# A change to a kernel

A Trainium2 kernel in raw Bass. Each change is traced through the code before it is run; then its result is given, and at the end why.

## The inputs

From the reference program:

~~~python
kernel_name = 'mk_macaron_d1_jaxref_r8_b293f8'
~~~

The reference program's inputs, by name, type and shape:

~~~text
L0_attn_x: float32 [2, 2048, 128]
L0_attn_rope_cos: float32 [508, 4]
L0_attn_rope_sin: float32 [508, 4]
L0_attn_wq: float32 [128, 128]
L0_attn_wk: float32 [128, 128]
L0_attn_wv: float32 [128, 128]
L0_attn_wo: float32 [128, 128]
L0_attn_q_norm_w: float32 [8]
L0_attn_k_norm_w: float32 [8]
L0_ffn_gate_w: float32 [8, 128]
L0_ffn_w_gate: float32 [8, 128, 176]
L0_ffn_w_up: float32 [8, 128, 176]
L0_ffn_w_down: float32 [8, 176, 128]
L0_ffn_sw_gate: float32 [128, 176]
L0_ffn_sw_up: float32 [128, 176]
L0_ffn_sw_down: float32 [176, 128]
L0_ffn_shared_gate_w: float32 [1, 128]
~~~

## The kernel

This version passes the check below. Parts that the changes do not touch are left out, as marked.

~~~python
from contextlib import ExitStack
import concourse.bass as bass
from concourse import mybir
F32 = mybir.dt.float32
F32R = mybir.dt.float32r
BF16 = mybir.dt.bfloat16
ALU = mybir.AluOpType
ACT = mybir.ActivationFunctionType
AX = mybir.AxisListType
P = 128
D = 128
BATCH, SEQ = 2, 2048
T = BATCH * SEQ
NT = T // P
BLK = 512
NB = T // BLK
TPB = BLK // P
BPS = SEQ // BLK
E = 8
I = 176
R = (E + 1) * I
CH = -(-R // P)
TAIL = R - (CH - 1) * P
TAIL_UP = P // 2
assert 0 < TAIL <= TAIL_UP and E * I <= (CH - 1) * P
HEADS, HD = 16, 8
HD1 = HD + 1
BH = BATCH * HEADS
PATCH = 508
KT = SEQ // P
LN_EPS, RMS_EPS = 1e-5, 1e-6
# ... lines 32 to 37 stand in the diff
KR = len(PAIRS) * HD
MR = 3
MROW = KR
KS = KR + MR
HALF = P // 2
assert KS <= HALF
HI, LO = 0, 1
PASSES = [(HI, HI), (HI, LO), (LO, HI)]
def flat(a):
    return a[:] if len(a.shape) == 2 else a[:].rearrange("p c d -> p (c d)")
def prime(eng, *sems):
    for s in sems:
        eng.sem_inc(s, PRIME)
def build(nc, x_in, rope_cos, rope_sin, wq, wk, wv, wo, q_norm_w, k_norm_w, gate_w, w_gate, w_up,
# ... lines 52 to 54 left out
    out_dram = out.rearrange("b (n p) d -> p (b n) d", p=P)
    q_rows = nc.dram_tensor("q_rows", (BH, HD, 3, SEQ), BF16).ap()
    k_rows = nc.dram_tensor("k_rows", (BH, HD, 3, SEQ), BF16).ap()
    sum_rows = nc.dram_tensor("sum_rows", (BH, HD1, SEQ), F32).ap()
    comb_rows = [nc.dram_tensor("comb_rows" + tag, (E + 1, T), F32).ap() for tag in ("1", "3")]
    nc.disable_value_cache = True
    with ExitStack() as ctx:
        def sb(name, shape, dt=F32):
            return ctx.enter_context(nc.sbuf_tensor(name, shape, dt))
        def sem(name):
            return ctx.enter_context(nc.semaphore(name))
        ps = ctx.enter_context(nc.psum_tensor("ps", [P, 8, BLK], F32))
        x = sb("x", [P, NT, D])
        stats = sb("stats", [P, NT, 6])
# ... lines 69 to 75 stand in the diff
        head_mean = sb("head_mean", [P, HEADS])
        swap = sb("swap", [P, P])
        rank = sb("rank", [P, E])
        gateT = [sb("gateT" + part, [P, P], F32R) for part in ("_hi", "_lo")]
        wqT = [sb("wqT" + part, [P, D], F32R) for part in ("_hi", "_lo")]
        wkT = [sb("wkT" + part, [P, D], F32R) for part in ("_hi", "_lo")]
        wvT = [sb("wvT" + part, [P, D], F32R) for part in ("_hi", "_lo")]
        woT = sb("woT", [P, D])
        norm_w = sb("norm_w", [P, 2])
        rope = sb("rope", [P, 2, BLK])
        logits = sb("logits", [P, NT, E + 1])
        v = sb("v", [P, BATCH, HEADS, KT, HD])
        combT = v[0:E + 1].rearrange("p b h t d -> p (b h t d)")
        q_head = [sb(f"q_head{i}", [P, SEQ], BF16) for i in range(BUFS)]
        k_head = [sb(f"k_head{i}", [P, SEQ], BF16) for i in range(BUFS)]
# ... lines 91 to 106 stand in the diff
        qk_stored = [sem(f"qk_stored{i}") for i in range(2)]
        qkv_phase(nc, sem, ps, xnT, (wqT, wkT, wvT), norm_w, head_mean, swap, rope, ident, v,
                  q_rows, k_rows, q_head, k_head, qk_loaded, qk_stored)
        with ExitStack() as sums_ctx:
            def kept(name, shape, dt=F32):
                return sums_ctx.enter_context(nc.sbuf_tensor("at_" + name, shape, dt))
            sums_stored = sem("sums_stored")
            o_loaded = [sem(f"o_loaded{b}") for b in range(BATCH)]
            o = kept("o", [P, BPS, BLK])
            den = kept("den", [P, BLK])
            inv = kept("inv", [P, BLK])
            late = Late(sem, kept, ps, x, stats, xnT, ident, gateT, logits, rank, combT, comb_rows[1], woT,
                        block_rows, sum_rows, o, den, inv, o_loaded)
# ... lines 120 to 126 stand in the diff
    consts = sem("ld_consts")
    filled = sem("ld_filled")
    turned = sem("ld_turned")
    copied = sem("ld_copied")
    lows = sem("ld_lows")
    with ExitStack() as tmp:
        def tb(name, shape, dt=F32):
            return tmp.enter_context(nc.sbuf_tensor(name, shape, dt))
        raw = tb("ld_raw", [P, 4, D])
# ... lines 136 to 144 left out
        def _(sp):
            sp.dma_start(ident[:], g["c_ident"]).then_inc(consts, 16)
            for i, w in enumerate(("wq", "wk", "wv", "wo")):
                sp.dma_start(raw[:, i, :], g[w]).then_inc(consts, 16)
# ... lines 149 to 160 left out
            w_loaded, loaded = g["w_loaded"], g["loaded"]
            for i, (routed, shared) in enumerate((("w_gate", "sw_gate"), ("w_up", "sw_up"))):
                sp.dma_start(raw_w[i][:, 0:E * I].rearrange("h (e i) -> h e i", e=E),
                               g[routed].rearrange("e h i -> h e i")).then_inc(w_loaded[i], 16)
                sp.dma_start(raw_w[i][:, E * I:R], g[shared]).then_inc(w_loaded[i], 16)
            tail_up = (CH - 1) * P + TAIL_UP
# ... lines 167 to 173 stand in the diff
            sp.dma_start(down[0:I - P, full + 1, :], g["sw_down"][P:I, :]).then_inc(w_loaded[2], 16)
            sp.dma_start(g["block_rows"][:], g["c_block_rows"]).then_inc(loaded, 16)
            sp.dma_start(g["head_mean"][:], g["c_head_mean"]).then_inc(loaded, 16)
            sp.dma_start(g["swap"][:], g["c_swap"]).then_inc(loaded, 16)
            sp.dma_start(g["rank"][:], g["c_rank"]).then_inc(loaded, 16)
            sp.wait_ge(consts, 16 * 15)
# ... lines 180 to 190 left out
        def _(pe):
            pe.wait_ge(consts, 16 * 15)
            for i in range(4):
                pe.transpose(ps[:, i, 0:D], raw[:, i, :], ident[:]).then_inc(turned, 1)
            pe.transpose(ps[:, 4, 0:E + 1], raw_gate[:], ident[0:E + 1, 0:E + 1]).then_inc(turned, 1)
            pe.matmul(ps[:, 5, 0:2], dim_rows[:], raw_nw[:], start=True, stop=True).then_inc(turned, 1)
            for i in range(2):
                for n in range(TPB):
                    last = pe.transpose(ps[0:HD // 2, 6 + i, n * P:(n + 1) * P], raw_rope[:, i, n, :], ident[:])
                last.then_inc(turned, 1)
            pe.wait_ge(lows, 4)
            for i in range(2):
                pe.wait_ge(copied, 7 + i)
                pe.matmul(ps[:, i, :], pair_rows[:, i, :], ropeT[:, i, :], start=True, stop=True).then_inc(turned, 1)
        @block.vector
        def _(dve):
# ... lines 207 to 221 left out
            dve.wait_ge(turned, 6)
# ... lines 223 to 240 left out
def norm_phase(nc, sem, tag, ps, x, stats, xnT, ident, gateT=None, logits=None,
               weights=(), late=None):
# ... lines 243 to 246 left out
    turned = sem(tag + "_turned")
    rounded = sem(tag + "_rounded")
# ... lines 249 to 252 left out
    kept = sem(tag + "_kept")
    TURNED, SCORED, BACK, BANKS = 0, 3, 5, 3
    NE = E + 1
    with ExitStack() as tmp:
        def tb(name, shape):
            return tmp.enter_context(nc.sbuf_tensor(f"{tag}_{name}", shape, F32))
# ... lines 259 to 267 left out
        xn = tb("xn", [P, 2, TPB, D])
# ... lines 269 to 271 left out
        def _(dve):
# ... lines 273 to 285 left out
            def low(b):
                dve.wait_ge(rounded, b + 1)
                cols = slice(b * BLK, (b + 1) * BLK)
                dve.tensor_tensor(xnT[LO][:, cols], ps[:, TURNED + b % BANKS, :], xnT[HI][:, cols].bitcast(F32),
                                  ALU.subtract).then_inc(rest, 1)
            for b in range(NB):
                if b >= 2:
                    dve.wait_ge(turned, b - 1)
# ... lines 294 to 302 left out
        def _(pe):
            def route(b):
                pe.wait_ge(rest, b + 1)
                if b >= 2:
                    pe.wait_ge(scored_kept, b - 1)
                for n, (wp, xp) in enumerate(PASSES):
                    last = pe.matmul(ps[:, SCORED + b % 2, :], gateT[wp][:], xnT[xp][:, b * BLK:(b + 1) * BLK],
                                     start=(n == 0), stop=(n == len(PASSES) - 1))
                last.then_inc(scored, 1)
            def turn_back(b):
                pe.wait_ge(scored_kept, b + 1)
                if b >= 2:
                    pe.wait_ge(kept, b - 1)
                for j in range(TPB):
                    last = pe.transpose(ps[:, BACK + b % 2, j * NE:(j + 1) * NE], scoresT[:, b % 2, j * P:(j + 1) * P],
                                        ident[0:NE, 0:NE])
                last.then_inc(back, 1)
            for b in range(NB + 4):
                if b < NB:
# ... lines 322 to 326 left out
                    last.then_inc(turned, 1)
# ... lines 328 to 332 left out
        def _(act):
            act.wait_ge(step, 7)
            act.activation(std[:], var[:], ACT.Sqrt).then_inc(rooted, 1)
            for b in range(NB + 4):
                if b < NB:
                    act.wait_ge(turned, b + 1)
                    act.activation(xnT[HI][:, b * BLK:(b + 1) * BLK], ps[:, TURNED + b % BANKS, :], ACT.Copy).then_inc(rounded, 1)
                if gateT is not None and 2 <= b < NB + 2:
                    n = b - 2
                    act.wait_ge(scored, n + 1)
# ... lines 343 to 350 stand in the diff
                    n = b - 4
                    act.wait_ge(back, n + 1)
                    act.activation(logits[:, n * TPB:(n + 1) * TPB, :],
                                   ps[:, BACK + n % 2, 0:TPB * NE].rearrange("p (n e) -> p n e", e=NE),
                                   ACT.Copy).then_inc(kept, 1)
        @block.gpsimd
        def _(pool):
            for i, (raw, parts, _, _) in enumerate(weights):
                pool.wait_ge(w_rounded, i + 1)
                for c in range(0, CH * P, W_PIECE):
                    cols = slice(c, c + W_PIECE)
# ... lines 362 to 368 left out
def routing_phase(nc, sem, tag, ps, logits, rank, ident, combT, comb_rows, comb_stored):
# ... lines 370 to 373 left out
    turned = sem(tag + "_turned")
    kept = [sem(f"{tag}_kept{i}") for i in range(2)]
    NE = E + 1
    BANKS = 4
    with ExitStack() as tmp:
        def tb(name, shape, dt=F32):
            return tmp.enter_context(nc.sbuf_tensor(f"{tag}_{name}", shape, dt))
# ... lines 381 to 384 left out
        first = tb("first", [P, NT, E])
# ... lines 386 to 393 left out
        def _(dve):
# ... lines 395 to 401 left out
            dve.tensor_tensor(ex[:], lg, wide(top[:, 0, :]), ALU.subtract).then_inc(shifted, 1)
# ... lines 403 to 424 left out
            for b in range(1, NB, 2):
                dve.wait_ge(turned, b + 1)
                dve.tensor_copy(combT[:, b * BLK:(b + 1) * BLK],
                                ps[0:NE, b % BANKS, :]).then_inc(kept[1], 1)
        @block.scalar
        def _(act):
# ... lines 431 to 433 left out
            for b in range(0, NB, 2):
                act.wait_ge(turned, b + 1)
                act.activation(combT[:, b * BLK:(b + 1) * BLK],
                               ps[0:NE, b % BANKS, :], ACT.Copy).then_inc(kept[0], 1)
        @block.tensor
        def _(pe):
            pe.wait_ge(split, 1)
            for b in range(NB):
                if b >= BANKS:
                    pe.wait_ge(kept[b % 2], (b - BANKS) // 2 + 1)
                for j in range(TPB):
                    last = pe.transpose(ps[0:NE, b % BANKS, j * P:(j + 1) * P], comb[:, b * TPB + j, :], ident[:])
                last.then_inc(turned, 1)
        @block.sync
        def _(sp):
            for n in range(NB // 2):
                cols = slice(2 * n * BLK, 2 * (n + 1) * BLK)
# ... lines 451 to 470 stand in the diff
        cuts = [0] + [r for r in range(1, rows[c]) if (c * P + r) % I == 0] + [rows[c]]
        pieces.append([(a, b, (c * P + a) // I) for a, b in zip(cuts, cuts[1:])])
    def cw_count(n):
        return 16 * sum(len(pieces[m % CH]) for m in range(n % CW, n + 1, CW))
    with ExitStack() as tmp:
        def tb(name, shape, dt=F32):
            return tmp.enter_context(nc.sbuf_tensor(f"{tag}_{name}", shape, dt))
# ... lines 478 to 607 stand in the diff
                blk, c = divmod(n, CH)
                for a, b, expert in pieces[c]:
                    row = comb_rows[expert:expert + 1, blk * BLK:(blk + 1) * BLK]
                    sp.dma_start(cw[a:b, n % CW, :], row.broadcast_to([b - a, BLK])).then_inc(cw_loaded[n % CW], 16)
            def store(blk):
                sp.wait_ge(added, blk + 1 + PRIME)
                sp.dma_start(out_dram[:, blk * TPB:(blk + 1) * TPB, :],
                             x[:, blk * TPB:(blk + 1) * TPB, :]).then_inc(stored, 16)
# ... lines 616 to 625 stand in the diff
                    beside.store_comb(sp, 1)
                    sp.wait_ge(comb_stored, 16 * 2)
                load(n)
                if out_dram is not None and n >= 2 * CH - 1 and n % CH == CH - 1:
                    store(n // CH - 1)
            if out_dram is not None:
                store(NB - 1)
            if out_dram is not None:
                sp.wait_ge(stored, 16 * NB)
def qkv_phase(nc, sem, ps, xnT, weights, norm_w, head_mean, swap, rope, ident, v, q_rows, k_rows,
# ... lines 636 to 657 left out
    ORDER = turned_blocks + [n for n in range(NB) if n not in turned_blocks]
# ... lines 659 to 665 left out
    with ExitStack() as tmp:
        def tb(name, shape, dt=F32):
            return tmp.enter_context(nc.sbuf_tensor("qk_" + name, shape, dt))
# ... lines 669 to 675 left out
        parts = tb("parts", [P, 2, 2, 3, BLK], BF16)
        block = tmp.enter_context(nc.Block())
        @block.tensor
        def _(pe):
            def project(m):
                cols = ORDER[m] * BLK
                for i in range(2):
                    if m >= 2:
                        pe.wait_ge(normed, 2 * (m - 2) + i + 1)
                    for n, (wp, xp) in enumerate(PASSES):
                        last = pe.matmul(ps[:, QK + 2 * (m % 2) + i, :], weights[i][wp][:], xnT[xp][:, cols:cols + BLK],
                                         start=(n == 0), stop=(n == len(PASSES) - 1))
                    last.then_inc(projected, 1)
            def project_v(m):
                if m >= 1:
                    pe.wait_ge(v_kept, m)
                for j in range(TPB):
                    tokens = slice(ORDER[m] * BLK + j * P, ORDER[m] * BLK + (j + 1) * P)
# ... lines 694 to 697 left out
            def mean(m):
                if m >= 1:
                    pe.wait_ge(rooted, m)
                for i in range(2):
                    pe.wait_ge(squared, 2 * m + i + 1)
                    for j in range(TPB):
                        at = (i * TPB + j) * HEADS
# ... lines 705 to 775 left out
        def _(dve):
            def split(m):
                par = m % 2
# ... lines 779 to 786 left out
            for m in range(NB):
                par = m % 2
# ... lines 789 to 834 left out
def load_head(sp, q, k, q_rows, k_rows, loaded):
    for base in (HALF, 0):
        for part in range(3):
            first = PAIRS.index((part, 0))
            times = 3 - part
            rows = slice(base + first * HD, base + (first + times) * HD)
# ... lines 841 to 843 left out
SUM_DMAS = BPS
ROWS_OF_BATCH = HEADS * BPS
def load_sums(sp, b, sum_rows, o, den, loaded):
    heads = sum_rows[b * HEADS:(b + 1) * HEADS]
    sp.dma_start(den[b * ROWS_OF_BATCH:(b + 1) * ROWS_OF_BATCH, :],
                 heads[:, HD, :].rearrange("h (n t) -> h n t", n=BPS)).then_inc(loaded, 16)
    for n in range(BPS):
        sp.dma_start(o[:, n, :], heads[:, 0:HD, n * BLK:(n + 1) * BLK]).then_inc(loaded, 16)
def attention_phase(nc, sem, kept, ps, v, identb, q, k, vals, q_rows, k_rows, qk_loaded, qk_stored,
# ... lines 853 to 857 left out
    AHEAD, LAG = 2, 9
    TURNS = BH - AHEAD
    SRING = 3
    MRING = 2
    VSTEPS = 4
# ... lines 863 to 881 left out
    def entry(h, g, c, last=False):
        return 1 + h * ENTRIES + g * CHUNKS + c + (1 if g > TURN_MAXIMA and not last else 0)
    def bank(i, g, c, last=False):
# ... lines 885 to 887 left out
    with ExitStack() as tmp:
# ... lines 889 to 895 left out
        prob = tmp.enter_context(nc.sbuf_tensor("at_prob", [P, PROBS, CHUNKS, BLK], F32))
        block = tmp.enter_context(nc.Block())
        S, M, O = 0, SRING, SRING + 2 * MRING
        @block.gpsimd
        def _(pool):
# ... lines 901 to 903 left out
            def split(h, i):
                at = h * VSTEPS
# ... lines 906 to 935 left out
        def _(sp):
# ... lines 937 to 944 left out
            def turn(h, i):
                place_maxima(h + 1, (i + 1) % BUFS)
                sp.wait_ge(weighed, (h + 1) * KT + PRIME)
                load_head(sp, q[i], k[i], q_rows[h + BUFS], k_rows[h + BUFS], qk_loaded[i])
                store_sums(h)
# ... lines 950 to 970 left out
        def _(act):
# ... lines 972 to 986 left out
            def turn(h, i, last=False):
# ... lines 988 to 1006 left out
        def _(pe):
            def maxima(h, i, j):
# ... lines 1009 to 1011 left out
                at = M + 2 * (j // 2 % MRING) + j % 2
# ... lines 1013 to 1028 left out
            def weigh(h, i, g, half, last=False):
# ... lines 1030 to 1039 left out
            def turn(h, i, loads=None, last=False):
# ... lines 1041 to 1082 left out
        def _(dve):
            def reduce(h, i, j):
                dve.wait_ge(max_scored, h * PAIRS_OF_HEAD + j + 1)
                at = M + 2 * (j % MRING)
                dve.tensor_reduce(mx[i][:, j // 2, j % 2:j % 2 + 1], ps[:, at:at + 2, :].rearrange("p a t -> p (a t)"),
                                  AX.X, ALU.max).then_inc(max_reduced, 1)
            def turn(h, i, last=False):
                for j in range(2, PAIRS_OF_HEAD):
                    reduce(h, i, j)
                if not last:
                    for j in range(2):
                        reduce(h + 1, (i + 1) % BUFS, j)
                dve.wait_ge(max_reduced, (h + 1) * PAIRS_OF_HEAD)
                if not (isinstance(h, int) and h < BUFS):
                    dve.wait_ge(max_split, (h - BUFS + 1) * VSTEPS)
                dve.tensor_reduce(neg[i][:], mx[i][:], AX.X, ALU.max, negate=True).then_inc(max_found, 1)
# ... lines 1099 to 1107 left out
            dve.wait_ge(values_placed, BH)
# ... lines 1109 to 1112 left out
class Late:
    def __init__(self, sem, kept, ps, x, stats, xnT, ident, gateT, logits, rank, combT, comb_rows, woT,
                 block_rows, sum_rows, o, den, inv, o_loaded):
        self.ps, self.x, self.stats, self.xnT, self.ident = ps, x, stats, xnT, ident
        self.gateT, self.logits, self.rank, self.combT, self.comb_rows = gateT, logits, rank, combT, comb_rows
# ... lines 1118 to 1123 left out
        self.added = sem("lt_added")
# ... lines 1125 to 1127 left out
        self.turned = sem("lt_turned")
        self.high = sem("lt_high")
        self.low = sem("lt_low")
# ... lines 1131 to 1133 left out
        self.logits_kept = sem("lt_logits_kept")
        self.chained = sem("lt_chained")
        self.shifted = sem("lt_shifted")
        self.exped = sem("lt_exped")
        self.split = sem("lt_split")
        self.comb_turned = sem("lt_comb_turned")
        self.comb_kept = sem("lt_comb_kept")
        self.comb_stored = sem("lt_comb_stored")
# ... lines 1142 to 1148 stand in the diff
        self.top = kept("top", [P, 6, NH])
        self.comb = kept("comb", [P, NH, E + 1])
        self.count = 0
    def tiles(self, b):
        return slice(b * NT // BATCH, (b + 1) * NT // BATCH)
    def load_sums(self, sp, b):
        load_sums(sp, b, self.sum_rows, self.o, self.den, self.o_loaded[b])
    def invert(self, dve, b):
        rows = rows_of(b * BPS)
        dve.wait_ge(self.o_loaded[b], 16 * (1 + BPS))
        dve.reciprocal(self.inv[rows, :], self.den[rows, :]).then_inc(self.inverted, 1)
    def spread_out(self, pe, blk, bank, ring):
        pe.wait_ge(self.inverted, blk // BPS + 1)
        if blk >= ring:
            pe.wait_ge(self.divided, blk - ring + 1)
        pe.matmul(self.ps[:, bank, :], self.block_rows[rows_of(blk), blk, :], self.inv[rows_of(blk), :],
                  start=True, stop=True).then_inc(self.spread, 1)
    def divide(self, dve, blk, bank):
        dve.wait_ge(self.spread, blk + 1)
        if blk >= 2:
            dve.wait_ge(self.projected, blk - 1)
        dve.tensor_tensor(self.oT[:, blk % 2, :], self.o[:, blk % BPS, :], self.ps[:, bank, :],
                          ALU.mult).then_inc(self.divided, 1)
    def project(self, pe, blk, bank, ring):
        pe.wait_ge(self.divided, blk + 1)
        if blk >= ring:
            pe.wait_ge(self.added, blk - ring + 1)
        for j in range(TPB):
            last = pe.matmul(self.ps[:, bank, j * D:(j + 1) * D], self.oT[:, blk % 2, j * P:(j + 1) * P], self.woT[:],
                             start=True, stop=True)
        last.then_inc(self.projected, 1)
    def add(self, dve, blk, bank):
        dve.wait_ge(self.projected, blk + 1)
        tiles = self.x[:, blk * TPB:(blk + 1) * TPB, :].rearrange("p n d -> p (n d)")
        dve.tensor_tensor(tiles, self.ps[:, bank, :], tiles, ALU.add).then_inc(self.added, 1)
        dve.wait_ge(self.added, blk + 1)
        for j in range(blk * TPB, (blk + 1) * TPB):
            last = dve.bn_stats(self.stats[:, j, :], self.x[:, j, :])
        last.then_inc(self.step, 1)
    def vary(self, dve, b):
# ... lines 1189 to 1191 left out
        at = b * (BPS + 7) + BPS
        dve.wait_ge(self.step, at)
        dve.tensor_tensor(total, even[:, :, 1], odd[:, :, 1], ALU.add).then_inc(self.step, 1)
        dve.tensor_tensor(diff, even[:, :, 1], odd[:, :, 1], ALU.subtract).then_inc(self.step, 1)
        dve.tensor_tensor(within, even[:, :, 2], odd[:, :, 2], ALU.add).then_inc(self.step, 1)
        dve.wait_ge(self.step, at + 3)
        dve.scalar_tensor_tensor(between, diff, 0.25, diff, ALU.mult, ALU.mult).then_inc(self.step, 1)
        dve.tensor_scalar(spread, within, 1.0 / D, LN_EPS, ALU.mult, ALU.add).then_inc(self.step, 1)
# ... lines 1200 to 1209 left out
    def normalize(self, dve, blk):
        if blk >= 2:
            dve.wait_ge(self.turned, blk - 1)
        for j in range(TPB):
            n = blk * TPB + j
            last = dve.tensor_scalar(self.xn[:, blk % 2, j, :], self.x[:, n, :], self.small[:, 3, n:n + 1],
                                     self.small[:, 8, n:n + 1], ALU.subtract, ALU.mult)
        last.then_inc(self.normed, 1)
    def turn(self, pe, blk, bank, ring):
        pe.wait_ge(self.normed, blk + 1)
        if blk >= ring:
            pe.wait_ge(self.logits_kept, blk - ring + 1)
        for j in range(TPB):
            last = pe.transpose(self.ps[:, bank, j * P:(j + 1) * P], self.xn[:, blk % 2, j, :], self.ident[:])
        last.then_inc(self.turned, 1)
    def keep_high(self, act, blk, bank):
        act.wait_ge(self.turned, blk + 1)
        act.activation(self.xnT[HI][:, blk * BLK:(blk + 1) * BLK], self.ps[:, bank, :], ACT.Copy).then_inc(self.high, 1)
    def keep_low(self, dve, blk, bank):
        cols = slice(blk * BLK, (blk + 1) * BLK)
        dve.wait_ge(self.high, blk + 1)
        dve.tensor_tensor(self.xnT[LO][:, cols], self.ps[:, bank, :], self.xnT[HI][:, cols].bitcast(F32),
                          ALU.subtract).then_inc(self.low, 1)
    def score(self, pe, blk, bank):
        pe.wait_ge(self.low, blk + 1)
        for n, (wp, xp) in enumerate(PASSES):
            last = pe.matmul(self.ps[:, bank, :], self.gateT[wp][:], self.xnT[xp][:, blk * BLK:(blk + 1) * BLK],
                             start=(n == 0), stop=(n == len(PASSES) - 1))
        last.then_inc(self.scored, 1)
    def keep_scores(self, act, blk, bank):
        act.wait_ge(self.scored, blk + 1)
        if blk >= 1:
            act.wait_ge(self.back, blk)
        act.activation(self.scoresT[:], self.ps[0:E + 1, bank, :], ACT.Copy).then_inc(self.scored_kept, 1)
    def turn_back(self, pe, blk, bank):
        NE = E + 1
        pe.wait_ge(self.scored_kept, blk + 1)
        for j in range(TPB):
            last = pe.transpose(self.ps[:, bank, j * NE:(j + 1) * NE], self.scoresT[:, j * P:(j + 1) * P],
                                self.ident[0:NE, 0:NE])
        last.then_inc(self.back, 1)
    def keep_logits(self, act, blk, bank):
        NE = E + 1
        act.wait_ge(self.back, blk + 1)
        act.activation(self.logits[:, blk * TPB:(blk + 1) * TPB, :],
                       self.ps[:, bank, 0:TPB * NE].rearrange("p (n e) -> p n e", e=NE), ACT.Copy).then_inc(self.logits_kept, 1)
# ... lines 1256 to 1265 left out
    def route(self, dve, b, stage):
        NE, NH = E + 1, NT // BATCH
        ex, prob, key, first, both, rest = [self.wide[:, i, :, :] for i in range(6)]
# ... lines 1269 to 1306 left out
    def turn_comb(self, pe, blk, bank, ring):
        pe.wait_ge(self.split, blk // BPS + 1)
        if blk >= ring:
            pe.wait_ge(self.comb_kept, blk - ring + 1)
        for j in range(TPB):
            last = pe.transpose(self.ps[0:E + 1, bank, j * P:(j + 1) * P], self.comb[:, blk % BPS * TPB + j, :], self.ident[:])
        last.then_inc(self.comb_turned, 1)
    def keep_comb(self, dve, blk, bank):
        dve.wait_ge(self.comb_turned, blk + 1)
        dve.tensor_copy(self.combT[:, blk * BLK:(blk + 1) * BLK], self.ps[0:E + 1, bank, :]).then_inc(self.comb_kept, 1)
    def store_comb(self, sp, b):
        cols = slice(b * SEQ, (b + 1) * SEQ)
        sp.wait_ge(self.comb_kept, (b + 1) * BPS)
        sp.dma_start(self.comb_rows[:, cols], self.combT[:, cols]).then_inc(self.comb_stored, 16)
    def tail_pe(self, pe, at, M):
        if at in (4, 5, 7, 9):
            blk = (4, 5, 7, 9).index(at)
            self.spread_out(pe, blk, M + blk % 2, 2)
        if at in (6, 8, 10, 12):
            blk = (6, 8, 10, 12).index(at)
            self.project(pe, blk, M + 2 + blk % 2, 2)
        if 19 <= at < 19 + BPS:
            self.turn(pe, at - 19, M + at - 19, BPS)
        if 22 <= at < 22 + BPS:
# ... lines 1331 to 1338 stand in the diff
        if 20 <= at < 20 + BPS:
            self.keep_high(act, at - 20, M + at - 20)
        if 23 <= at < 23 + BPS:
            self.keep_scores(act, at - 23, M + at - 23)
        if 25 <= at < 25 + BPS:
            self.keep_logits(act, at - 25, M + at - 25)
# ... lines 1345 to 1347 left out
    def tail_dve(self, dve, M):
        self.invert(dve, 0)
        for blk in range(BPS + 1):
# ... lines 1351 to 1356 left out
        for blk in range(BPS):
            self.normalize(dve, blk)
            if blk >= 1:
                self.keep_low(dve, blk - 1, M + blk - 1)
        self.keep_low(dve, BPS - 1, M + BPS - 1)
        for stage in range(6):
# ... lines 1363 to 1418 stand in the diff
        "L0_ffn_shared_gate_w"]
def _constants():
    import numpy as np
    row = np.arange(P)
    col = np.arange(CH * P)
    expert = np.tile(np.arange(E + 1), 3)
# ... lines 1425 to 1456 left out
~~~

## The check

Each version is built for the chip and then run in the instruction-level simulator with its race detector on. The run must end, and the outputs must be finite and agree with the reference within bounds. A version can fail by a data race, a semaphore race, a deadlock, NaN or inf, wrong values, a read of memory that it has not written, or a refusal by the build. The simulator fills memory that was never written with NaN and refuses most reads of bytes that still belong to an earlier tile.

## Change 1, to the kernel above

~~~diff
--- before.py
+++ after.py
@@ -32,6 +32,7 @@
 BUFS = 3
 PROBS = 4
 W_DMAS = (3, 2, 3)
+W_AFTER = (1, 2, 5)
 PRIME = 1
 W_PIECE = 208
 PAIRS = [(0, 0), (0, 1), (0, 2), (1, 0), (1, 1), (2, 0)]
@@ -69,7 +70,7 @@
         xnT = [sb("xnT" + part, [P, T], F32R) for part in ("_hi", "_lo")]
         wgate = [sb("wgate" + part, [P, CH * P], F32R) for part in ("_hi", "_lo")]
         wup = [sb("wup" + part, [P, CH * P], F32R) for part in ("_hi", "_lo")]
-        wdown = sb("wdown", [P, CH, D])
+        wdown = [sb("wdown" + part, [P, CH, D], F32R) for part in ("_hi", "_lo")]
         ident = sb("ident", [P, P])
         identb = sb("identb", [P, P], BF16)
         block_rows = sb("block_rows", [P, NB, P])
@@ -91,16 +92,16 @@
         vals = [sb(f"vals{i}", [P, KT, 32]) for i in range(BUFS)]
         with ExitStack() as weights_ctx:
             raw_w = [weights_ctx.enter_context(nc.sbuf_tensor("raw_" + w, [P, CH * P], F32))
-                     for w in ("wgate", "wup")] + [flat(wdown)]
+                     for w in ("wgate", "wup", "wdown")]
             w_loaded = [sem("ld_" + w) for w in ("wgate", "wup", "wdown")]
             loaded = sem("ld_loaded")
             load_phase(nc, sem, sb, locals())
             norm_phase(nc, sem, "n1", ps, x, stats, xnT, ident, gateT, logits,
-                       weights=list(zip(raw_w, (wgate, wup), w_loaded, W_DMAS)),
-                       late=((loaded, 16 * 4), (w_loaded[2], 16 * W_DMAS[2])))
+                       weights=list(zip(raw_w, (wgate, wup, wdown), w_loaded, W_DMAS)),
+                       late=((loaded, 16 * 4),))
         comb_stored = sem("r1_comb_stored")
         routing_phase(nc, sem, "r1", ps, logits, rank, ident, combT, comb_rows[0], comb_stored)
-        expert_phase(nc, sem, "e1", ps, x, xnT, wgate, wup, wdown, comb_rows[0], comb_stored, ident,
+        expert_phase(nc, sem, "e1", ps, x, xnT, wgate, wup, wdown, comb_rows[0], comb_stored, ident, q_head,
                      stats=stats)
         norm_phase(nc, sem, "n2", ps, x, stats, xnT, ident)
         qk_loaded = [sem(f"qk_loaded{i}") for i in range(BUFS)]
@@ -120,7 +121,7 @@
             attention_phase(nc, sem, kept, ps, v, identb, q_head, k_head, vals, q_rows, k_rows, qk_loaded,
                             qk_stored, sum_rows, sums_stored, late)
             expert_phase(nc, sem, "e3", ps, x, xnT, wgate, wup, wdown, comb_rows[1], late.comb_stored, ident,
-                         out_dram=out_dram, beside=late, sums_stored=sums_stored)
+                         q_head, out_dram=out_dram, beside=late, sums_stored=sums_stored)
 def load_phase(nc, sem, sb, g):
     ps, ident, raw_w = g["ps"], g["ident"], g["raw_w"]
     x_loaded = [sem(f"ld_x_loaded{i}") for i in range(4)]
@@ -167,7 +168,7 @@
             sp.dma_start(raw_w[0][:, tail_up:tail_up + TAIL], g["sw_up"][:, I - TAIL:I]).then_inc(w_loaded[0], 16)
             full = E * I // P
             assert full * P == E * I and (CH - full - 1) * P < I <= (CH - full) * P
-            down = raw_w[2].rearrange("p (c d) -> p c d", c=CH)
+            down = raw_w[2][:].rearrange("p (c d) -> p c d", c=CH)
             sp.dma_start(down[:, 0:full, :],
                            g["w_down"].rearrange("e i h -> (e i) h").rearrange("(c p) h -> p c h", p=P)).then_inc(w_loaded[2], 16)
             sp.dma_start(down[:, full, :], g["sw_down"][0:P, :]).then_inc(w_loaded[2], 16)
@@ -343,8 +344,8 @@
                     if n >= 2:
                         act.wait_ge(back, n - 1)
                     act.activation(scoresT[:, n % 2, :], ps[0:NE, SCORED + n % 2, :], ACT.Copy).then_inc(scored_kept, 1)
-                if 1 <= b < 1 + len(weights):
-                    raw, parts, arrived, dmas = weights[b - 1]
+                if len(weights) and b in W_AFTER:
+                    raw, parts, arrived, dmas = weights[W_AFTER.index(b)]
                     act.wait_ge(arrived, 16 * dmas)
                     act.activation(flat(parts[HI]), raw[:], ACT.Copy).then_inc(w_rounded, 1)
                 if gateT is not None and b >= 4:
@@ -451,20 +452,22 @@
                 for i in range(2):
                     sp.wait_ge(kept[i], n + 1)
                 sp.dma_start(comb_rows[:, cols], combT[:, cols]).then_inc(comb_stored, 16)
-def expert_phase(nc, sem, tag, ps, x, xnT, wgate, wup, wdown, comb_rows, comb_stored, ident, stats=None,
+def expert_phase(nc, sem, tag, ps, x, xnT, wgate, wup, wdown, comb_rows, comb_stored, ident, room, stats=None,
                  out_dram=None, beside=None, sums_stored=None):
     gated = sem(tag + "_gated")
     upped = sem(tag + "_upped")
     silued = sem(tag + "_silued")
     weighted = sem(tag + "_weighted")
     downed = sem(tag + "_downed")
+    product = sem(tag + "_product")
+    rounded = sem(tag + "_rounded")
     hidden_ready = sem(tag + "_hidden_ready")
     summed_kept = sem(tag + "_summed_kept")
     turned = sem(tag + "_turned")
     added = sem(tag + "_added")
     stored = sem(tag + "_stored")
     rows = [P] * (CH - 1) + [TAIL]
-    CW = 8
+    CW, HIDDENS, DOWN_AFTER = 8, BUFS, 3
     cw_loaded = [sem(f"{tag}_cw_loaded{c}") for c in range(CW)]
     pieces = []
     for c in range(CH):
@@ -478,130 +481,127 @@
         cw = tb("cw", [P, CW, BLK])
         silu = tb("silu", [P, 2, BLK])
         part = tb("part", [P, 2, BLK])
-        hidden = tb("hidden", [P, 2, BLK])
+        hidden = [[room[i][:, m * SEQ // 2:(m + 1) * SEQ // 2].bitcast(F32R) for i in range(HIDDENS)] for m in (HI, LO)]
         yT = tb("yT", [P, BLK])
         block = tmp.enter_context(nc.Block())
-        GATE, UP, SIDE, Y, YT = 0, 2, 4, 6, 7
-        def over_blocks(first, turn):
-            first()
-            for blk in range(NB):
-                turn(blk, blk % 2, blk == NB - 1)
+        GATE, UP, Y, YT = 0, 2, 6, 7
+        UPS = 4 if beside is None else 3
+        SIDE = (UP + 3, YT)
+        N = NB * CH
         @block.tensor
         def _(pe):
-            def up(blk, par, c):
-                n, i, cols = blk * CH + c, (par + c) % 2, slice(c * P, (c + 1) * P)
-                tokens = bass.ds(blk * BLK, BLK)
-                if not (isinstance(n, int) and n < 2):
-                    pe.wait_ge(hidden_ready, n - 1)
-                for bank, w, done in ((GATE, wgate, gated), (UP, wup, upped))[:1 if c == CH - 1 else 2]:
-                    for m, (wp, xp) in enumerate(PASSES):
-                        last = pe.matmul(ps[:, bank + i, :], w[wp][:, cols], xnT[xp][:, tokens],
-                                         start=(m == 0), stop=(m == len(PASSES) - 1))
-                    last.then_inc(done, 1)
-            def down(blk, par, c):
-                pe.wait_ge(hidden_ready, blk * CH + c + 1)
+            def up(n):
+                blk, c = divmod(n, CH)
+                cols, tokens = slice(c * P, (c + 1) * P), slice(blk * BLK, (blk + 1) * BLK)
+                if n >= 2:
+                    pe.wait_ge(product if (n - 2) % CH == CH - 1 else silued, n - 1)
+                for m, (wp, xp) in enumerate(PASSES):
+                    last = pe.matmul(ps[:, GATE + n % 2, :], wgate[wp][:, cols], xnT[xp][:, tokens],
+                                     start=(m == 0), stop=(m == len(PASSES) - 1))
+                last.then_inc(gated, 1)
+                if c == CH - 1:
+                    return
+                if n >= UPS:
+                    pe.wait_ge(hidden_ready, n - UPS + 1)
+                for m, (wp, xp) in enumerate(PASSES):
+                    last = pe.matmul(ps[:, UP + n % UPS, :], wup[wp][:, cols], xnT[xp][:, tokens],
+                                     start=(m == 0), stop=(m == len(PASSES) - 1))
+                last.then_inc(upped, 1)
+            def down(n):
+                blk, c = divmod(n, CH)
+                pe.wait_ge(hidden_ready, n + 1)
                 if c == 0:
                     pe.wait_ge(summed_kept, blk + PRIME)
-                pe.matmul(ps[:, Y, :], wdown[0:rows[c], c, :], hidden[0:rows[c], (par + c) % 2, :],
-                          start=(c == 0), stop=(c == CH - 1)).then_inc(downed, 1)
-            def first():
-                for c in range(3):
-                    up(0, 0, c)
-                down(0, 0, 0)
-            def turn(blk, par, last):
-                for c in range(3, CH + 3):
-                    if c < CH:
-                        up(blk, par, c)
-                    elif not last:
-                        up(blk + 1, 1 - par, c - CH)
-                    if c - 2 < CH:
-                        down(blk, par, c - 2)
-                    elif not last:
-                        down(blk + 1, 1 - par, c - 2 - CH)
+                for m, (wp, hp) in enumerate(PASSES):
+                    last = pe.matmul(ps[:, Y, :], wdown[wp][0:rows[c], c, :], hidden[hp][n % HIDDENS][0:rows[c], :],
+                                     start=(c == 0 and m == 0), stop=(c == CH - 1 and m == len(PASSES) - 1))
+                last.then_inc(downed, 1)
+            for s in range(N + DOWN_AFTER + 1):
+                if s < N:
+                    up(s)
+                if DOWN_AFTER <= s < N + DOWN_AFTER:
+                    down(s - DOWN_AFTER)
+                if beside is not None:
+                    beside.beside_pe(pe, s, SIDE)
+                blk, c = divmod(s - DOWN_AFTER - 1, CH)
+                if c == CH - 1 and blk >= 0:
+                    pe.wait_ge(summed_kept, blk + 1 + PRIME)
+                    pe.wait_ge(added, blk + PRIME)
                     if beside is not None:
-                        beside.beside_pe(pe, blk * CH + c, SIDE)
-                pe.wait_ge(summed_kept, blk + 1 + PRIME)
-                pe.wait_ge(added, blk + PRIME)
-                for j in range(TPB):
-                    tr = pe.transpose(ps[:, YT, j * P:(j + 1) * P], yT[:, j * P:(j + 1) * P], ident[:])
-                tr.then_inc(turned, 1)
-            over_blocks(first, turn)
+                        beside.leave_bank(pe, blk)
+                    for j in range(TPB):
+                        tr = pe.transpose(ps[:, YT, j * P:(j + 1) * P], yT[:, j * P:(j + 1) * P], ident[:])
+                    tr.then_inc(turned, 1)
         @block.scalar
         def _(act):
-            def gate(blk, par, c):
-                n, i = blk * CH + c, (par + c) % 2
+            def gate(n):
+                r = rows[n % CH]
                 act.wait_ge(gated, n + 1)
-                if not (isinstance(n, int) and n < 2):
+                if n >= 2:
                     act.wait_ge(weighted, n - 1)
-                act.activation(silu[0:rows[c], i, :], ps[0:rows[c], GATE + i, :], ACT.Silu).then_inc(silued, 1)
+                act.activation(silu[0:r, n % 2, :], ps[0:r, GATE + n % 2, :], ACT.Silu).then_inc(silued, 1)
+            def high(n):
+                r = rows[n % CH]
+                act.wait_ge(product, n + 1)
+                if n >= HIDDENS:
+                    act.wait_ge(downed, n - HIDDENS + 1)
+                act.activation(hidden[HI][n % HIDDENS][0:r, :], ps[0:r, UP + n % UPS, :], ACT.Copy).then_inc(rounded, 1)
+            prime(act, summed_kept)
+            for s in range(N + DOWN_AFTER):
+                if s < N:
+                    gate(s)
                 if beside is not None:
-                    beside.beside_act(act, n, SIDE)
-            def first():
-                gate(0, 0, 0)
-                gate(0, 0, 1)
-            def turn(blk, par, last):
-                for c in range(2, CH + 2):
-                    if c < CH:
-                        gate(blk, par, c)
-                    elif not last:
-                        gate(blk + 1, 1 - par, c - CH)
-                act.wait_ge(downed, (blk + 1) * CH)
-                act.activation(yT[:], ps[:, Y, :], ACT.Copy).then_inc(summed_kept, 1)
-            prime(act, summed_kept)
-            over_blocks(first, turn)
+                    beside.beside_act(act, s, SIDE)
+                if 1 <= s < N + 1:
+                    high(s - 1)
+                blk, c = divmod(s - DOWN_AFTER, CH)
+                if c == CH - 1 and blk >= 0:
+                    act.wait_ge(downed, (blk + 1) * CH)
+                    act.activation(yT[:], ps[:, Y, :], ACT.Copy).then_inc(summed_kept, 1)
         @block.gpsimd
         def _(pool):
-            def weigh(blk, par, c):
-                n, i = blk * CH + c, (par + c) % 2
+            for n in range(N):
+                r = rows[n % CH]
                 pool.wait_ge(silued, n + 1)
                 pool.wait_ge(cw_loaded[n % CW], cw_count(n))
-                if not (isinstance(n, int) and n < 2):
-                    pool.wait_ge(hidden_ready, n - 1)
-                pool.tensor_tensor(part[0:rows[c], i, :], silu[0:rows[c], i, :], cw[0:rows[c], n % CW, :],
+                if n >= 2:
+                    pool.wait_ge(product, n - 1)
+                pool.tensor_tensor(part[0:r, n % 2, :], silu[0:r, n % 2, :], cw[0:r, n % CW, :],
                                    ALU.mult).then_inc(weighted, 1)
-            for c in range(CH):
-                weigh(0, 0, c)
-            for c in range(CH):
-                weigh(1, 1, c)
-            for it in range(1, NB // 2):
-                for par in range(2):
-                    for c in range(CH):
-                        weigh(it * 2 + par, par, c)
         @block.vector
         def _(dve):
-            def multiply(blk, par, c):
-                n, i = blk * CH + c, (par + c) % 2
+            def multiply(n):
+                blk, c = divmod(n, CH)
                 dve.wait_ge(weighted, n + 1)
-                up = ps[TAIL_UP:TAIL_UP + TAIL, GATE + i, :]
+                up = ps[TAIL_UP:TAIL_UP + TAIL, GATE + n % 2, :]
                 if c < CH - 1:
                     dve.wait_ge(upped, blk * (CH - 1) + c + 1)
-                    up = ps[:, UP + i, :]
-                if not (isinstance(n, int) and n < 2):
-                    dve.wait_ge(downed, n - 1)
-                dve.tensor_tensor(hidden[0:rows[c], i, :], part[0:rows[c], i, :], up, ALU.mult).then_inc(hidden_ready, 1)
+                    up = ps[:, UP + n % UPS, :]
+                dve.tensor_tensor(ps[0:rows[c], UP + n % UPS, :], part[0:rows[c], n % 2, :], up,
+                                  ALU.mult).then_inc(product, 1)
+            def low(n):
+                r = rows[n % CH]
+                dve.wait_ge(rounded, n + 1)
+                dve.tensor_tensor(hidden[LO][n % HIDDENS][0:r, :], ps[0:r, UP + n % UPS, :],
+                                  hidden[HI][n % HIDDENS][0:r, :].bitcast(F32), ALU.subtract).then_inc(hidden_ready, 1)
+            prime(dve, added)
+            for s in range(N + DOWN_AFTER + 1 + TPB):
+                if s < N:
+                    multiply(s)
+                if 1 <= s < N + 1:
+                    low(s - 1)
+                blk, c = divmod(s - DOWN_AFTER - 1, CH)
+                if c == CH - 1 and 0 <= blk < NB:
+                    dve.wait_ge(turned, blk + 1)
+                    tiles = x[:, blk * TPB:(blk + 1) * TPB, :].rearrange("p n d -> p (n d)")
+                    dve.scalar_tensor_tensor(tiles, ps[:, YT, :], 0.5, tiles, ALU.mult, ALU.add).then_inc(added, 1)
+                blk, j = divmod(s - DOWN_AFTER - 1 - CH, CH)
+                if stats is not None and j < TPB and blk >= 0:
+                    if j == 0:
+                        dve.wait_ge(added, blk + 1 + PRIME)
+                    dve.bn_stats(stats[:, blk * TPB + j, :], x[:, blk * TPB + j, :])
                 if beside is not None:
-                    beside.beside_dve(dve, n, SIDE)
-            def first():
-                for c in range(3 + TPB):
-                    multiply(0, 0, c)
-            def turn(blk, par, last):
-                for c in range(3 + TPB, CH + 3):
-                    if c < CH:
-                        multiply(blk, par, c)
-                    elif not last:
-                        multiply(blk + 1, 1 - par, c - CH)
-                dve.wait_ge(turned, blk + 1)
-                tiles = x[:, bass.ds(blk * TPB, TPB), :].rearrange("p n d -> p (n d)")
-                dve.scalar_tensor_tensor(tiles, ps[:, YT, :], 0.5, tiles, ALU.mult, ALU.add).then_inc(added, 1)
-                for j in range(TPB):
-                    if not last:
-                        multiply(blk + 1, 1 - par, 3 + j)
-                    if stats is not None:
-                        dve.wait_ge(added, blk + 1 + PRIME)
-                        dve.bn_stats(stats[:, bass.ds(blk * TPB + j, 1), :].rearrange("p n s -> p (n s)"),
-                                     x[:, bass.ds(blk * TPB + j, 1), :].rearrange("p n d -> p (n d)"))
-            prime(dve, added)
-            over_blocks(first, turn)
+                    beside.beside_dve(dve, s, SIDE)
         @block.sync
         def _(sp):
             def load(n):
@@ -616,10 +616,11 @@
             if beside is None:
                 sp.wait_ge(comb_stored, 16 * (NB // 2))
             else:
-                sp.wait_ge(sums_stored, 16 * SUM_DMAS * BH + PRIME)
-                beside.load_sums(sp, 1)
                 sp.wait_ge(comb_stored, 16)
             for n in range(NB * CH):
+                if beside is not None and n == 3:
+                    sp.wait_ge(sums_stored, 16 * SUM_DMAS * BH + PRIME)
+                    beside.load_sums(sp, 1)
                 if n >= CW:
                     sp.wait_ge(weighted, n - CW + 1)
                 if beside is not None and n == BPS * CH:
@@ -1142,7 +1143,7 @@
         NH = NT // BATCH
         self.oT = kept("oT", [P, 2, BLK])
         self.small = kept("small", [P, 9, NT])
-        self.xn = kept("xn", [P, 2, TPB, D])
+        self.xn = self.oT[:].rearrange("p i (t d) -> p i t d", d=D)
         self.scoresT = kept("scoresT", [E + 1, BLK])
         self.ex9 = kept("ex9", [P, NH, 1])
         self.wide = kept("wide", [P, 6, NH, E])
@@ -1331,8 +1332,8 @@
             self.score(pe, at - 22, M + at - 22)
         if 24 <= at < 24 + BPS:
             self.turn_back(pe, at - 24, M + at - 24)
-        if 41 <= at < 41 + BPS:
-            self.turn_comb(pe, at - 41, M + at - 41, BPS)
+        if 37 <= at < 37 + BPS:
+            self.turn_comb(pe, at - 37, M + at - 37, BPS)
     def tail_act(self, act, at, M):
         if at == 16:
             self.root(act, 0)
@@ -1363,56 +1364,66 @@
             self.route(dve, 0, stage)
         for blk in range(BPS):
             self.keep_comb(dve, blk, M + blk)
+    TURNS = (19, 21, 26, 31)
+    def leave_bank(self, pe, blk):
+        if blk == 0:
+            pe.wait_ge(self.added, NB)
+        elif blk < 3:
+            pe.wait_ge(self.logits_kept, BPS + 2 * blk)
+        elif blk == 3:
+            pe.wait_ge(self.comb_kept, NB)
     def beside_pe(self, pe, n, S):
         for i in range(BPS):
             blk = BPS + i
             if n == 6 + 2 * i:
-                self.spread_out(pe, blk, S, 1)
+                self.spread_out(pe, blk, S[0], 1)
             if n == 8 + 2 * i:
-                self.project(pe, blk, S + 1, 1)
-            if n == 20 + 3 * i:
-                self.turn(pe, blk, S + i % 2, 2)
-            if n == 23 + 3 * i:
-                self.score(pe, blk, S + i % 2)
-            if n == 25 + 3 * i:
-                self.turn_back(pe, blk, S + i % 2)
-            if n == 43 + i:
-                self.turn_comb(pe, blk, S + i % 2, 2)
+                self.project(pe, blk, S[1], 1)
+            if n == self.TURNS[i]:
+                self.turn(pe, blk, S[i % 2], 2)
+            if n == self.TURNS[i] + 3:
+                self.score(pe, blk, S[i % 2])
+            if n == self.TURNS[i] + 5:
+                self.turn_back(pe, blk, S[i % 2])
+            if n == 45 + i:
+                self.turn_comb(pe, blk, S[i % 2], 2)
     def beside_act(self, act, n, S):
         if n == 17:
             self.root(act, 1)
         for i in range(BPS):
             blk = BPS + i
-            if n == 21 + 3 * i:
-                self.keep_high(act, blk, S + i % 2)
-            if n == 24 + 3 * i:
-                self.keep_scores(act, blk, S + i % 2)
-            if n == 26 + 3 * i:
-                self.keep_logits(act, blk, S + i % 2)
-        if n == 37:
+            if n == self.TURNS[i] + 1:
+                self.keep_high(act, blk, S[i % 2])
+            if n == self.TURNS[i] + 4:
+                self.keep_scores(act, blk, S[i % 2])
+            if n == self.TURNS[i] + 6:
+                self.keep_logits(act, blk, S[i % 2])
+        if n == 39:
             self.exps_shared(act, 1)
             self.exps(act, 1)
     def beside_dve(self, dve, n, S):
-        if n == 3:
+        if n == 4:
             self.invert(dve, 1)
-        for i in range(BPS):
-            blk = BPS + i
-            if n == 6 + 2 * i:
-                self.divide(dve, blk, S)
-            if n == 8 + 2 * i:
-                self.add(dve, blk, S + 1)
-            if n == 18 + 3 * i:
-                self.normalize(dve, blk)
-            if n == 21 + 3 * i:
-                self.keep_low(dve, blk, S + i % 2)
-            if n == 43 + i:
-                self.keep_comb(dve, blk, S + i % 2)
         if n == 15:
             self.vary(dve, 1)
         if n == 17:
             self.invert_root(dve, 1)
-        if 36 <= n < 42:
-            self.route(dve, 1, n - 36)
+        for i in range(BPS):
+            blk = BPS + i
+            if n == 6 + 2 * i:
+                self.divide(dve, blk, S[0])
+            if n == 8 + 2 * i:
+                self.add(dve, blk, S[1])
+            if n == self.TURNS[i] - 2:
+                self.normalize(dve, blk)
+            if n == self.TURNS[i] + 1:
+                self.keep_low(dve, blk, S[i % 2])
+            if n == 45 + i:
+                self.keep_comb(dve, blk, S[i % 2])
+        if n == 37:
+            self.route(dve, 1, 0)
+        if 39 <= n < 44:
+            self.route(dve, 1, n - 38)
 _INS = ["L0_attn_x", "L0_attn_rope_cos", "L0_attn_rope_sin", "L0_attn_wq", "L0_attn_wk", "L0_attn_wv",
         "L0_attn_wo", "L0_attn_q_norm_w", "L0_attn_k_norm_w", "L0_ffn_gate_w", "L0_ffn_w_gate",
         "L0_ffn_w_up", "L0_ffn_w_down", "L0_ffn_sw_gate", "L0_ffn_sw_up", "L0_ffn_sw_down",
~~~

### Trace

**Step 1, hunks in order.**
- `W_AFTER = (1, 2, 5)`: the `norm_phase` slots where ACT rounds each weight.
- `wdown` becomes an F32R pair [P, 13, 128]. A separate `raw_wdown` is staged in `weights_ctx`, the third weight joins `weights`, and the `w_loaded[2]` entry leaves `late`.
- Both `expert_phase` calls receive `q_head` as `room`.
- `expert_phase` gets new semaphores `product` and `rounded`, `HIDDENS`=3, `DOWN_AFTER`=3, UPS=4 (e1) or 3 (e3), SIDE=(5, 7), three-pass down matmuls, and products held in PSUM.
- sync: the `sums_stored` wait and `load_sums` move to n=3.
- `Late`: `xn` aliases `oT`, `turn_comb` moves to 37, and `leave_bank`, `TURNS` and a new schedule appear.

**Step 2, weights.** Constants: R=1584, CH=13, TAIL=48, NB=8, N=104. The three weights are taken at b=1, 2, 5, so `w_rounded` reaches 3. ACT waits 16*3 on `w_loaded[2]`, which three DMAs raise. 1664/208 = 8 pieces exactly. The gpsimd lines that form the low part are left out; `flat` already handles three dimensions. For n2, `len(weights)` is 0, so nothing runs.

**Step 3, unwritten bytes.** `raw[:]` is now read whole for the third weight. The printed DMAs fill chunk 12 only in rows 0:48 (`down[0:I - P, full + 1, :]`, full=11). Are rows 48:128 written? `raw_wup` has the same gap in columns 1584:1664, and the unchanged code reads it whole. The load phase has a `filled` semaphore whose users are left out. Whether it covers `raw_w[2]` is not shown. Downstream, `wdown[wp][0:rows[c], c, :]` takes only rows 0:48 of chunk 12. This stays the main uncertainty.

**Step 4, space.** Printed persistent tensors sum to about 152,296 B. e3 adds about 23,680 B of printed kept tensors and 26,624 B of its own, under about 208 KiB. In attention, `prob` is large and several tensors are left out. Growth there is 6,656 for `wdown` less 4,096 for `xn`, or 2,560 B. That total cannot be formed.

**Step 5, hidden buffers.** `room[i]` is 2048 bf16. Each half is 1024 bf16 = 2048 B = 512 F32R, matching BLK. `q_head` loads belong to the later qkv and attention phases for e1, and to an ended block for e3. `high(n)` waits `downed >= n-2`, the end of `down(n-3)`. `low(n)` follows `rounded`, so LO inherits that order.

**Step 6, UP and GATE banks.** `up(n)` waits `hidden_ready >= n-UPS+1`, so `low(n-UPS)`, the last reader, is done; ACT's read precedes it through `rounded`. Tail n=12: PE returns before the up matmul, and DVE writes the product to UP+0. The earlier user (n=9 or 8) was read by a `low` issued earlier on the same DVE. `up(15)` or `up(16)` then waits for `low(12)`. GATE: ordinary slots need `silued`; after a tail, `product if (n - 2) % CH == CH - 1` covers DVE's read of rows 64:112. The multiply has one PSUM input and a 4-byte output; `low` likewise has one PSUM input. Both are legal.

**Step 7, deadlock in the main pipeline.** PE trip s waits for `low(s-3)`, on DVE trip s-2, whose multiply needs `up(s-2)`: earlier. In e3 `up(s)` needs the same `low(s-3)`. ACT `high(s-1)` needs `down(s-4)`, PE trip s-1. ACT trip 15 writes `yT` after `down(12)`, PE trip 15. PE trip 16 needs `summed_kept` 2 for `down(13)`, already given by ACT 15. DVE trip 16 takes `turned` from PE trip 16. The last transpose is s=107, inside range(108); the last statistics are s=108..111, inside range(112).

**Step 8, silu, part and counts.** `gate(n)` waits `weighted >= n-1`; gpsimd waits `product >= n-1`, the real last reader of `part`. `upped` counts 12 per block, as `blk * (CH - 1) + c + 1` says. cw reuse waits `weighted >= n-7`.

**Step 9, bank 7 shared by YT and SIDE[1].** Block transposes fall at s=16, 29, 42, 55.
- s=16: `leave_bank` waits Late `added` 8, done on DVE trip 14.
- s=29: `logits_kept` 6, from ACT trip 27.
- s=42: 8, from ACT trip 37.
- s=55: `comb_kept` 8, from DVE trip 48.

The reverse direction: `turn` at 21 waits `normed` 6, from `normalize` on DVE trip 19, after DVE's YT read at 16. `turn` at 31 waits `normed` 8, from trip 29, where `normalize` follows the YT read. `turn_comb` at 46 needs `split`, routed at trip 43, after the read at 42. VectorE is strict FIFO by the Trainium skill's TensorE page, and each signal rides on the later instruction. Every later block has no SIDE user.

**Step 10, bank 5 and scoresT.** Spreads end at 12, read by DVE 12. Turns at 19 and 26: the latter needs `logits_kept` 5, ACT 25. `scoresT` at 25 waits `back` 5, PE 24. At 26 and 31 turn_back precedes turn, and all counts rise in block order.

**Step 11, `xn` over `oT`.** Before the first `normalize` (trip 17) DVE has passed `add(7)`, which waited `projected` 8, so PE no longer reads `oT`. `normalize(6)` waits `turned` 5. Batch 0 similarly passes its adds first. `invert_root` now precedes `normalize` in trip 17; its closing wait is in lines left out, though batch 0 seems to need the same ordering.

**Step 12, sync order.** Loads n=0..2 now precede the `sums_stored` wait. Could cw overwrite a source of store DMAs still in flight? The staging tensor is in lines left out; `attention_phase` receives `kept`, which outlives e3, so such staging can be kept. `invert` at DVE 4 needs loads issued after three cw slots, with no cycle. At n=52 `store_comb` needs `comb_kept` 8 at trip 48, and cw reaches 51 by then.

**Step 13, attention tail.** `turn_comb` at 37 still waits `split`, and its banks finished with `keep_logits` at 28. ACT's exps position is left out.

**Step 14, weighing.** No printed line gives a fault. The riskiest new access is the bank 7 sharing, closed by `leave_bank` and by `normed`/`split`. The residual risks are the unseen fill of `raw_wdown`, the staging of the sums and attention space. A pass is forecast.

Verdict before the run: it passes the check (chance of passing: 73 in 100).

### Result

The version failed with a data race.

~~~text
RaceCondition: Single-core race (core 0)
WRITE(ps) without proper synchronization with prior op READ(ps) which is DVE instruction #1729, but this WRITE is only synchronized with DVE instructions through #1728.
Prior Instruction I-28162 : DVE TensorTensor wait:S[e3_rounded]>=23 out=[dt.float32r@q_head1_set+512:[[1024, 128], [1, 512]]] in=[dt.float32@ps_set+1536:[[4096, 128], [1, 512]], dt.float32@q_head1_set:[[1024, 128], [1, 512]]] op=AluOpType.subtract  update:S[e3_hidden_ready]++1
Current Instruction I-28174 : DVE TensorTensor wait:S[e3_weighted]>=26 out=[dt.float32@ps_set+1536:[[4096, 48], [1, 512]]] in=[dt.float32@e3_part_set+512:[[1024, 48], [1, 512]], dt.float32@ps_set+262656:[[4096, 48], [1, 512]]] op=AluOpType.mult  update:S[e3_product]++1
~~~

## Trying a fix

The current instruction waits for `e3_weighted` 26, so it is `multiply(25)`, a tail slice; it writes bank 3, which is `UP + 25 % 3`. The prior one waits for `e3_rounded` 23, so it is `low(22)`, reading the same bank. An ordinary product waits for `upped`, and `up(n)` waited for `hidden_ready`. A tail has no up matmul. Its `gated` signal comes after `down(21)` at most, which counts 22 hidden slices, not 23; gpsimd's wait for `product` 24 reaches only `multiply(23)`, issued just before `low(22)`. Issue order on one engine, on which step 6 relied, is no wait. The change's in-place product at `UP + n % UPS` set this off. The tail must wait for `hidden_ready` `n - UPS + 1`. In e1 UPS=4, and `down(n - 4)` precedes the tail's gate matmul, which already covers it.

~~~diff
--- before.py
+++ after.py
@@ -578,4 +578,6 @@
                     dve.wait_ge(upped, blk * (CH - 1) + c + 1)
                     up = ps[:, UP + n % UPS, :]
+                else:
+                    dve.wait_ge(hidden_ready, n - UPS + 1)
                 dve.tensor_tensor(ps[0:rows[c], UP + n % UPS, :], part[0:rows[c], n % 2, :], up,
                                   ALU.mult).then_inc(product, 1)
~~~

For n=25 the wait asks for 23, the increment of `low(22)`, issued on DVE trip 23, so it cannot deadlock. Every tail, 12 to 103, gets the same order, and `hidden_ready` for that slot also follows ACT's read through `rounded`. No memory or count changes. The run stopped near slot 25 of e3, so the later routing, `turn_comb` and bank 7 handovers are still unrun; their printed waits recount correctly, leaving the left-out lines of `route` as the main risk. Chance of passing: 88 in 100.

The patched version passed the check.

The run confirms that ordering `multiply(25)` behind `low(22)` removes the race, and that the later bank 7 handovers and routing pass the check; the patched version was not run on a chip. The patch cures the fault with a real wait and keeps all of the change. For e1, and for n=12 in e3, it repeats an order already there. No other printed place needs it.

## Why change 1 failed

The deciding rule comes from the message: the checker wants a semaphore path or an explicit drain even between two DVE instructions, here from a read to a later write of the same bank. Issue order does not count as one.

On a chip this is likely harmless (not run): VectorE is strict FIFO, and `multiply(24)` and `low(23)` lie between. The Vector page's measured same-engine hazard is a read after write, removed by one intervening op. It does not measure this write after read.

The old kernel multiplied into SBUF `hidden` behind a `downed` wait, and never wrote the product to PSUM.

The trace in hindsight. Step 6 found the exact place: PE returns before the up matmul, and DVE writes UP at the tail. It closed this with "was read by a `low` issued earlier on the same DVE". Following the tail's only wait back would have shown the gap: `weighted` n+1, then `product` n-1, which is `multiply(n-2)`.

For UPS=4 the last reader `low(n-4)` precedes `multiply(n-2)`, so e1 is covered. For UPS=3, `low(n-3)` comes just after it. Step 6 merged the two cases as "n=9 or 8". In e3 the tail n=12 is rescued because `add` at trip 10 makes DVE wait on its own `added` count, before its `bn_stats` and after `low(9)`. No beside work runs on DVE at trip 23, and `normalize` at 24 waits only for `turned` 5, from too early a PE turn. So n=25 is the first exposed tail.

Step 14 then wrote "No printed line gives a fault", which was false, since the fault lay in printed lines. It also named bank 7 as the riskiest access. The patched version passed with that sharing unchanged; the tail write deserved that rank.

To carry over. When a write to a reused slot gets its order from another instruction's wait, here the up matmul's, check the branch that skips that instruction, for each ring depth. Trace its remaining semaphore waits back to the slot's last reader, even when that reader is on the same engine.
